# Two stacked attention layers with residual outputs over a batch of images

A Trainium2 kernel in Tile, and a series of changes to it. Each change is traced through the code, then its result is given.

For each of B = 4 images of N = 4096 tokens, `fast_path` runs two attention layers as a Python-unrolled list of `Step` objects, 128 per layer: 16 blocks of 8 in layer 0 and 8 blocks of 16 in layer 1. TensorE forms scores and value products in PSUM, with one slot per tag in `ps_main` and two slots of `side`; ScalarE and VectorE copy, split and sum the results, and DMAs move halves and outputs through DRAM. Side work is queued with `put(n, slot, ...)` and issued in slot "a" or "b" of step n, while `later_sums` queues VectorE sums with a step limit for each. Dependencies between tiles and the release of slots are tracked automatically, and from step `MANUAL_FROM` the code enters `tc.manual_schedule()`. At the end the range tests are counted into `off`, and `general_path` runs if the count is not zero.

## The inputs

The reference program's inputs, by name, type and shape:

~~~text
x: float32 [4, 64, 64, 256]
L0_conv_Wq: float32 [256, 32]
L0_conv_bq: float32 [32]
L0_conv_Wk: float32 [256, 32]
L0_conv_bk: float32 [32]
L0_conv_Wv: float32 [256, 256]
L0_conv_bv: float32 [256]
L0_conv_gamma: float32 []
L1_conv_Wf: float32 [256, 32]
L1_conv_bf: float32 [32]
L1_conv_Wg: float32 [256, 32]
L1_conv_bg: float32 [32]
L1_conv_Wh: float32 [256, 128]
L1_conv_bh: float32 [128]
L1_conv_Wo: float32 [128, 256]
L1_conv_bo: float32 [256]
~~~

## The kernel

This version passes the check below. Parts that the changes do not touch are left out, as marked.

~~~python
from contextlib import ExitStack
import concourse.bass as bass
import concourse.tile as tile
from concourse import mybir
from concourse.masks import make_identity
from concourse._compat import with_exitstack
F32 = mybir.dt.float32
F32R = mybir.dt.float32r
I32 = mybir.dt.int32
AF = mybir.ActivationFunctionType
ALU = mybir.AluOpType
AX = mybir.AxisListType
P = 128
QB = 512
QB0 = 256
NT = QB // P
S = 32
DOWN = 2.0**-13
EPS = 2.0**-12
UP = 2.0**12
AHEAD = 3
OUT_AT = (9, 10, 12, 13)
LAST_OUT_AT = (5, 6, 7, 8)
MOVED_AT = 1
KEEP, AHEAD_OF = 3, 1.0
Q_AHEAD = 6
VALUES_FROM = {7: 7 * 16 + 5, 6: 6 * 16 + 9}
VALUES_AT = [(0, ())] + [(2 * j - 2, (3, 7)) for j in range(1, 6)] + [(10, (1, 5, 9)), (13, (1, 5, 9))]
WIDE = 8
MANUAL_FROM = 8
SPLIT1 = (0, 2, 4, 6, 8, 10, 12, 14)
MOVED_LAST = (2, 3, 4, 5, 6, 7, 8)
WHOLE_LAST = (12, 14)
MOVED_IMAGE = (2, 3, 5, 6, 8, 9, 11, 12)
MOVED_SUMS = (3, 5, 7, 9, 11, 14)
SUM_MIN, SUM_MAX, VALUE_MAX, GAMMA_MAX = 2.0**-64, 2.0**96, 2.0**16, 2.0**14
def general_path(tc, x, w0, w1, wo, bo, gamma, out):
    nc = tc.nc
    B, N, C = x.shape
    NCC, NB, NI = C // P, N // QB, N // (2 * P)
    D = w0[0].shape[1]
    CV = (w0[4].shape[1], w1[4].shape[1])
    with ExitStack() as ctx:
        const = ctx.enter_context(tc.tile_pool(name="g_const", bufs=1))
        data = ctx.enter_context(tc.tile_pool(name="g_data", bufs=1))
        work = ctx.enter_context(tc.tile_pool(name="g_work", bufs=2))
        ps_st = ctx.enter_context(tc.tile_pool(name="g_ps_st", bufs=2, space=bass.MemoryType.PSUM))
        ps_acc = ctx.enter_context(tc.tile_pool(name="g_ps_acc", bufs=1, space=bass.MemoryType.PSUM))
        ps_side = ctx.enter_context(tc.tile_pool(name="g_ps_side", bufs=2, space=bass.MemoryType.PSUM))
        ident = const.tile([P, P], F32, name="g_ident")
        make_identity(nc, ident)
        ones = const.tile([P, P], F32, name="g_ones")
        nc.vector.memset(ones, 1.0)
        sel = const.tile([P, P], F32, name="g_sel")
# ... lines 55 to 58 left out
        for l, (q_w, q_b, k_w, k_b, v_w, v_b) in enumerate((w0, w1)):
# ... lines 60 to 62 left out
            ):
                w_sb = const.tile([P, NCC, P], F32, name=f"g_w{what}{l}")
                nc.vector.memset(w_sb, 0.0)
                b_sb = const.tile([P, 1], F32, name=f"g_b{what}{l}")
# ... lines 67 to 73 left out
            v_sb = const.tile([P, NCC, CV[l]], F32, name=f"g_wv{l}")
            nc.sync.dma_start(v_sb, v_w.rearrange("(c p) d -> p c d", p=P))
            wv.append(v_sb)
            vb_sb = const.tile([P, CV[l]], F32, name=f"g_bv{l}")
            nc.sync.dma_start(vb_sb, v_b.partition_broadcast(P))
            bv.append(vb_sb)
        wo_sb = const.tile([P, C], F32, name="g_wo")
        nc.sync.dma_start(wo_sb, wo)
        bo_sb = const.tile([P, C], F32, name="g_bo")
        nc.sync.dma_start(bo_sb, bo.partition_broadcast(P))
        gamma_sb = const.tile([P, 1], F32, name="g_gamma")
        nc.sync.dma_start(gamma_sb, gamma.partition_broadcast(P))
        def side_psum(name):
            return ps_side.tile([P, QB], F32, tag="g_side", name=name)
        with tc.For_i(0, B, 1, name="g_images") as b:
            xT = []
            for j in range(NB):
                x_nat = work.tile([P, NT, C], F32, tag="g_x_nat", name=f"g_x_nat_{j}")
                src = x[bass.ds(b, 1), j * QB : (j + 1) * QB, :].rearrange("b (t p) c -> p (b t) c", p=P)
                nc.sync.dma_start(x_nat, src)
                xT.append(data.tile([P, NCC, QB], F32, tag="g_xT", bufs=NB, name=f"g_xT_{j}"))
# ... lines 95 to 99 left out
            for l in range(2):
                q_t, k_t, v_t = [], [], []
                for j in range(NB):
                    for dst, w_sb, b_sb, what in ((q_t, wq[l], bq[l], "q"), (k_t, wk[l], bk[l], "k")):
                        dst.append(data.tile([P, QB], F32, tag=f"g_{what}", bufs=NB, name=f"g_{what}_{l}_{j}"))
# ... lines 105 to 108 left out
                    v_t.append(data.tile([P, NT, CV[l]], F32, tag=f"g_v{l}", bufs=NB, name=f"g_v_{l}_{j}"))
# ... lines 110 to 117 left out
                for j in range(NB):
                    m8 = work.tile([P, NT, NB], F32, tag="g_m8", name=f"g_m8_{l}_{j}")
                    diag = work.tile([P, NT, P], F32, tag="g_diag", name=f"g_diag_{l}_{j}")
                    for t in range(NT):
# ... lines 122 to 128 left out
                        m = work.tile([P, 1], F32, tag="g_m", name=f"g_m_{l}_{j}_{t}")
# ... lines 130 to 134 left out
                    acc = ps_acc.tile([P, NCC, QB], F32, tag="g_acc", name=f"g_acc_{l}_{j}")
                    p_sum = work.tile([P, 2, QB], F32, tag="g_p_sum", name=f"g_p_sum_{l}_{j}")
                    for i in range(NI):
                        st = ps_st.tile([P, 2, QB], F32, tag="g_st", name=f"g_st_{l}_{j}_{i}")
# ... lines 139 to 145 left out
                        p = work.tile([P, 2, QB], F32, tag="g_p", name=f"g_p_{l}_{j}_{i}")
# ... lines 147 to 164 left out
                    r = work.tile([P, QB], F32, tag="g_r", name=f"g_r_{l}_{j}")
                    nc.vector.reciprocal(r, ps)
                    o_sb = work.tile([P, NCC, QB], F32, tag="g_o", name=f"g_o_{l}_{j}")
# ... lines 168 to 173 left out
                    y = work.tile([P, NT, C], F32, tag="g_y", name=f"g_y_{j}")
# ... lines 175 to 186 left out
def fast_path(ctx: ExitStack, tc: tile.TileContext, x, w0, w1, wo, bo, gamma, out, off):
    nc = tc.nc
    B, N, C = x.shape
    NCC = C // P
    NB = N // QB
    D = w0[0].shape[1]
    CV = (w0[4].shape[1], w1[4].shape[1])
    W = C + 2
    assert C == 2 * P and CV == (C, P) and D == 32 and N % QB == 0
    G = (4, 2)
    NQ = (N // QB0, N // QB)
    NI = (N // (G[0] * P), N // (G[1] * P))
    NS = QB0 // P
    NH = N // QB0
    split = [[l == 0 or i in SPLIT1 for i in range(NI[l])] for l in range(2)]
    V1 = NI[1] - sum(split[1])
    PER_LAYER = NQ[0] * NI[0]
    PER_IMAGE = 2 * PER_LAYER
    assert NQ[1] * NI[1] == PER_LAYER
    const = ctx.enter_context(tc.tile_pool(name="const", bufs=1))
    data = ctx.enter_context(tc.tile_pool(name="data", bufs=1))
    work = ctx.enter_context(tc.tile_pool(name="work", bufs=2))
    dram = ctx.enter_context(tc.tile_pool(name="dram", bufs=1, space=bass.MemoryType.DRAM))
    ps_main = ctx.enter_context(tc.tile_pool(name="ps_main", bufs=1, space=bass.MemoryType.PSUM))
    ps_side = ctx.enter_context(tc.tile_pool(name="ps_side", bufs=2, space=bass.MemoryType.PSUM))
    turned = {}
    def load_squares(key, tokens):
        t = work.tile([P, NCC, QB0], F32, tag="squares", bufs=2, name="squares_" + "_".join(map(str, key)))
        for c in range(NCC):
            for a in range(P // S):
                ch = c * P + a * S
                nc.sync.dma_start(
                    t[a * S : (a + 1) * S, c, :].rearrange("j (b i) -> j b i", i=S),
                    tokens[:, ch : ch + S].rearrange("(b j) i -> j b i", j=S),
                )
        turned[key] = t
    def load_half(b, h):
        if b < B and h < NH:
            load_squares((b, 0, h), x[b, h * QB0 : (h + 1) * QB0, :])
    rows = {}
    LEAD_BUFS = sum(split[1])
    LEAD = V1 // NS
    def load_first(h):
        if h < NH:
            tiles = []
            for n in range(h * NS, (h + 1) * NS):
                tiles.append(data.tile([P, C], F32, tag="v1", bufs=V1, name=f"x_nat_{n}"))
                nc.sync.dma_start(tiles[-1], x[0, n * P : (n + 1) * P, :])
            rows[0, 0, h] = (tiles, ident)
    ident = work.tile([P, NT, QB0], F32, tag="moved", bufs=1, name="ident")[:, 0, :P]
    for h in range(LEAD):
        load_first(h)
    make_identity(nc, ident)
    ident_dram = dram.tile([P, P], F32, name="ident_dram")
    nc.sync.dma_start(ident_dram, ident)
    ones = const.tile([P, 1], F32, name="ones")
    nc.vector.memset(ones, 1.0)
    inverse = const.tile([P, 2, B * N // P], F32, name="inverse")
    seen_v = const.tile([P, 2, B * NH], F32, name="seen_v")
    down = const.tile([P, 1], F32, name="down")
    nc.vector.memset(down, -DOWN)
    nc.vector.memset(seen_v, 0.0)
    wqk, bqk, wv = [], [], []
    bv1 = const.tile([P, 1], F32, name="bv1")
    gamma_sb = const.tile([P, 1], F32, name="gamma")
    wo_sb = const.tile([P, C], F32, name="wo")
    for l, (q_w, q_b, k_w, k_b, v_w, v_b) in enumerate((w0, w1)):
        queue = (nc.scalar, nc.gpsimd)[l]
        w_sb = work.tile([P, NCC, 2 * D], F32, tag="small", bufs=4, name=f"wqk_whole{l}")
        b_sb = const.tile([P, 1], F32, name=f"bqk{l}")
# ... lines 257 to 259 left out
        w_parts = const.tile([P, NCC, 4 * D], F32R, name=f"wqk{l}")
        high, low = w_parts[:, :, : 2 * D], w_parts[:, :, 2 * D :]
        nc.scalar.copy(high, w_sb)
        nc.vector.tensor_sub(low, w_sb, high.bitcast(F32))
        wqk.append(w_parts)
        bqk.append(b_sb)
        v_sb = const.tile([P, NCC, CV[l]], F32, name=f"wv{l}")
# ... lines 267 to 271 left out
    def side_psum(name):
        return ps_side.tile([P, QB], F32, tag="side", name=name)
    v0 = []
    for j in range(NB):
        forms = {}
        for what, col in (("h", 1.0), ("l", 0.0), ("d", -EPS)):
            t = const.tile([P, NT, W], F32R, tag=f"v0{what}_{j}", name=f"v0{what}_{j}")
# ... lines 279 to 282 left out
    bias = dram.tile([2, C], F32, name="bias")
    def bias_unit():
        rows = work.tile([P, C], F32, tag="small", bufs=4, name="bias_v")
        nc.sync.dma_start(rows, w0[5].partition_broadcast(P))
        nc.vector.tensor_scalar(rows, rows, gamma_sb, None, ALU.mult)
        nc.sync.dma_start(bias[0:1, :], rows[0:1, :])
        wide_bias = work.tile([P, P], F32, tag="small", bufs=4, name="wide_bias")
        nc.vector.memset(wide_bias, 1.0)
        nc.vector.tensor_scalar(wide_bias, wide_bias, bv1, None, ALU.mult)
        ps = side_psum("ps_bias")[:, :C]
        nc.tensor.matmul(ps, wide_bias, wo_sb, start=True, stop=True)
        rows = work.tile([P, C], F32, tag="small", bufs=4, name="bias_o")
        nc.sync.dma_start(rows, bo.partition_broadcast(P))
        nc.vector.tensor_add(rows, rows, ps)
        nc.sync.dma_start(bias[1:2, :], rows[0:1, :])
    xT, x_parts, k_t, v_t, stored = {}, {}, {}, {}, {}
    qk_dram, x1_dram, xT_dram = {}, {}, {}
    q_t, moved_sums, first_p, later_sums, v_whole = {}, {}, [], [], {}
    todo = {}
    now = [-1]
    def put(n, slot, *stages):
        todo.setdefault((n, slot), []).extend(stages)
    def transpose_stages(b, l, h):
        key = (b, l, h)
        lead = b == l == 0 and h % 2 == 1
        def turn():
            tag = "v1_parts" if lead else "xT"
            xT[key] = data.tile([P, NCC, QB0], F32, tag=tag, bufs=LEAD_BUFS if lead else 1, name=f"xT_{b}_{l}_{h}")
            if key in rows:
                tiles, unit = rows.pop(key)
                ps = side_psum(f"psx_{b}_{l}_{h}").rearrange("p (c n) -> p c n", c=NCC)
                for c in range(NCC):
                    for t in range(NS):
                        nc.tensor.transpose(ps[:, c, t * P : (t + 1) * P], tiles[t][:, c * P : (c + 1) * P], unit)
                nc.scalar.copy(xT[key], ps)
            else:
                nc.vector.transpose(
                    xT[key].rearrange("p c n -> p (c n)"), turned[key].rearrange("p c n -> p (c n)")
                )
        def cut():
            x_parts[key] = [
                (data if lead else work).tile(
                    [P, NCC, QB0],
                    F32R,
                    tag="v1_parts" if lead else "squares",
                    bufs=LEAD_BUFS if lead else 2,
                    name=f"x{what}_{b}_{l}_{h}",
                )
                for what in "hl"
            ]
            nc.scalar.copy(x_parts[key][0], xT[key])
        def rest():
            nc.vector.tensor_sub(x_parts[key][1], xT[key], x_parts[key][0].bitcast(F32))
            if b == l == 0:
                load_first(h + LEAD)
        return turn, cut, rest
    def qk_stages(b, l, h):
# ... lines 340 to 344 left out
        t = {}
        def multiply():
            t["ps"] = side_psum(f"psqk_{b}_{l}_{h}")[:, :QB0]
            for c in range(NCC):
                for n in range(2):
                    nc.tensor.matmul(
                        t["ps"],
                        wqk[l][:, c, :],
                        x_parts[key][n][:, c, :],
                        start=(c == n == 0),
                        stop=(c == NCC - 1 and n == 1),
                    )
        def take():
            t["parts"] = data.tile(
                [P, QB0],
                F32R,
                tag="v1_parts" if lead else "qk_parts",
                bufs=LEAD_BUFS if lead else 1,
                name=f"qk_parts_{b}_{l}_{h}",
            )
            nc.scalar.copy(t["parts"][bottom, :].bitcast(F32), t["ps"][top, :])
        def add():
            whole = t["parts"][bottom, :].bitcast(F32)
            nc.vector.scalar_tensor_tensor(whole, t["ps"][bottom, :], bqk[l][bottom, :], whole, ALU.add, ALU.add)
        def cut():
            nc.scalar.copy(t["parts"][top, :], t["parts"][bottom, :].bitcast(F32))
        def rest():
            parts = t["parts"]
            nc.vector.tensor_sub(parts[bottom, :], parts[bottom, :].bitcast(F32), parts[top, :].bitcast(F32))
            if part == 0:
                qk_dram[b, l, j] = dram.tile([2, 2, D, QB], F32, name=f"qk_dram_{b}_{l}_{j}")
            nc.sync.dma_start(qk_dram[b, l, j].rearrange("h w d n -> (h w d) n")[:, cols], parts.bitcast(F32))
            if part == 1:
                stored[b, l, j] = now[0]
            if b == l == 0:
                near = parts.rearrange("(h w d) n -> h w d n", h=2, w=2)
                load_k(b, l, j, cols, near)
                if h == 0:
                    load_q(b, l, j, cols, near)
        return multiply, take, add, cut, rest
    def v_stages(b, l, h):
        key = (b, l, h)
        j, part = divmod(h, 2)
        t = {}
        cut_v = split[l][h if l == 1 else 0]
        def multiply():
            t["ps"] = ps = side_psum(f"psv_{b}_{l}_{h}")[:, : NS * CV[l]].rearrange("p (t c) -> p t c", c=CV[l])
            for n in range(NS):
                for c in range(NCC):
                    nc.tensor.matmul(
                        ps[:, n, :],
                        xT[key][:, c, n * P : (n + 1) * P],
                        wv[l][:, c, :],
                        start=(c == 0),
                        stop=(c == NCC - 1),
                    )
        def take():
            ps = t["ps"]
            seen = seen_v[:, l, b * NH + h : b * NH + h + 1]
            if cut_v:
                if l == 0:
                    tiles = slice(part * NS, (part + 1) * NS)
                    t["forms"] = [v0[j][what][:, tiles, :C] for what in ("h", "l", "d")]
                else:
                    v = data.tile([P, 3 * NS, P], F32R, tag="v1_parts", bufs=sum(split[1]), name=f"v_{b}_{h}")
                    t["forms"] = [v[:, n * NS : (n + 1) * NS, :] for n in range(3)]
                    v_t[b, h] = dict(zip("hld", t["forms"]))
                if b == B - 1 and h in WHOLE_LAST and l == 1:
                    v_whole[h] = (
                        const.tile([P, G[1], P], F32, tag=kept_whole, name=f"v_whole_{h}")
                        if h == NH - 2
                        else work.tile([P, G[1], P], F32, tag="moved", bufs=1, name=f"v_whole_{h}")
# ... lines 417 to 420 left out
            else:
                v_t[b, h] = data.tile([P, G[1], P], F32, tag="v1", bufs=V1, name=f"v_{b}_{h}")
                nc.scalar.copy(v_t[b, h], ps)
                nc.scalar.activation(ps, ps, AF.Abs, accum_out=seen)
        def rest():
            if cut_v:
                high, low, d = t["forms"]
                nc.vector.scalar_tensor_tensor(d, high.bitcast(F32), -1.0 - EPS, t["ps"], ALU.mult, ALU.add)
                nc.vector.scalar_tensor_tensor(low, d.bitcast(F32), UP, high.bitcast(F32), ALU.mult, ALU.add)
        return multiply, take, rest
    def project_stages(b, l, h):
        return transpose_stages(b, l, h), qk_stages(b, l, h), v_stages(b, l, h)
    def load_rows(dst, parts, which, order):
        for n, h in enumerate(order):
            nc.gpsimd.dma_start(dst[n * D : (n + 1) * D, :], parts[h, which])
    def load_q(b, l, j, cols=slice(0, QB), parts=None):
        if (b, l, j) not in q_t:
            q_t[b, l, j] = data.tile([P, QB], F32R, tag="q", bufs=2, name=f"q_{b}_{l}_{j}")
        parts = qk_dram[b, l, j].bitcast(F32R) if parts is None else parts
        load_rows(q_t[b, l, j][:, cols], parts, 0, (0, 0, 1, 1))
    def load_k(b, l, j, cols=slice(0, QB), parts=None):
        if (b, l, j) not in k_t:
            k_t[b, l, j] = data.tile([P, QB], F32R, tag="k", bufs=NB, name=f"k_{b}_{l}_{j}")
        parts = qk_dram[b, l, j].bitcast(F32R) if parts is None else parts
        load_rows(k_t[b, l, j][:, cols], parts, 1, (0, 1, 0, 1))
    def nothing():
        pass
# ... lines 448 to 454 left out
    def wide(name, until, dtype=F32):
        step = now[0] % PER_IMAGE - PER_LAYER
        until_step = until - (now[0] - now[0] % PER_IMAGE) - PER_LAYER
        def may_have(k):
            if isinstance(k, int):
                return True
            if isinstance(k, str):
                return step >= 0 and now[0] // PER_IMAGE == B - 1
            if dtype != F32R or step < 0:
                return False
            return now[0] // PER_IMAGE == B - 1 or until_step < VALUES_FROM[k[0]]
# ... lines 466 to 470 left out
        if isinstance(which, str):
            return const.tile([P, NT, QB0], dtype, tag=which, name=name)
        if not isinstance(which, int):
            return v0[which[0]][which[1]][:, :, :C]
        return work.tile([P, NT, QB0], dtype, tag=f"wide{which}", bufs=1, name=name)
    def small(name):
        return work.tile([P, C], F32, tag="small", bufs=4, name=name)
    class Step:
        def __init__(self, b, l, j, i):
            self.n = b * PER_IMAGE + l * PER_LAYER + j * NI[l] + i
            self.b, self.l, self.j, self.i = b, l, j, i
            self.first, self.last = i == 0, i == NI[l] - 1
            self.split = split[l][i]
            self.of_last = self.n >= last_block
            if self.of_last and i in WHOLE_LAST:
                self.split = False
            self.late = b == B - 1 and l == 1
            self.moved = MOVED_LAST if self.of_last else MOVED_IMAGE if self.late else MOVED_SUMS
            self.key = f"{b}_{l}_{j}_{i}"
        def scores(self):
# ... lines 491 to 496 left out
            st = ps_main.tile([P, G[l], n], F32, tag=tag, name=f"st_{self.key}")
# ... lines 498 to 517 left out
        def move_sum(self):
            b, j, i = self.b, self.j, self.i
            if self.l == 1 and i in self.moved:
                order, both = self.moved.index(i), 1 + self.late
                if order < both:
                    tag = accumulators[2 * (j % 2) + order] if self.late else "moved"
                    pool = const if self.late else work
                    moved_sums[b, j, order] = pool.tile(
# ... lines 526 to 532 left out
        def cut_low(self):
            if self.split:
                self.low = wide(f"low_{self.key}", self.n + 0.7, F32R)
                nc.vector.tensor_sub(self.low, self.p, self.high.bitcast(F32))
        def cut_both(self):
            if self.split:
                self.d = wide(f"d_{self.key}", self.n + (1.0 if self.l == 0 else 1.9), F32R)
                nc.vector.scalar_tensor_tensor(
                    self.d, self.low.bitcast(F32), -UP, self.high.bitcast(F32), ALU.mult, ALU.add
                )
        def add_up(self, p_sum):
            if self.l == 0 or self.i in self.moved:
                return
            kept = [i for i in range(NI[1]) if i not in self.moved]
            if self.i == kept[0]:
                first_p.append(self.p)
                return
            def issue():
                other = first_p.pop(0) if self.i == kept[1] else p_sum
                nc.vector.tensor_add(p_sum, other, self.p)
            later_sums.append((1.15, self.n + (KEEP if self.n < last_block else 0), issue, f"p_{self.key}"))
        def products_first(self, acc, s, what):
# ... lines 555 to 558 left out
            for g in range(G[0]):
# ... lines 560 to 565 left out
                )
        def products_second(self, acc, parts, halves=(slice(0, QB // QB0),), between=None):
            v = v_t[self.b, self.i]
            if self.of_last and self.i in v_whole:
                v = v_whole[self.i]
            last_split = max(i for i in SPLIT1 if not (self.of_last and i in WHOLE_LAST))
            for part in parts:
                p, v_part, which, first, last = {
                    "h": lambda: (self.high, v["h"], 0, self.i == SPLIT1[0], False),
                    "l": lambda: (self.low, v["l"], 0, False, self.i == last_split),
                    "d": lambda: (self.d, v["d"], 1, False, False),
                    "whole": lambda: (self.p, v, 1, self.i == 1, self.last),
                }[part]()
                for cols in halves:
                    if between and cols is not halves[0]:
                        between()
                    for g in range(G[1]):
                        nc.tensor.matmul(
                            acc[which].rearrange("p (a n) -> p a n", n=QB0)[:, cols, :],
                            v_part[:, g, :],
                            p[:, g * NS : (g + 1) * NS, :][:, cols, :],
                            start=first and g == 0,
                            stop=last and g == G[1] - 1 and cols is halves[-1],
                        )
    def out_rows(b, j, s):
        row = j * QB0 + s * P
        return out[b, row : row + P, :]
    def take_first(b, j, acc, o, s):
        o.append(work.tile([P, W], F32, tag="o", name=f"o_{b}_{j}_{s}"))
        nc.scalar.activation(o[s], acc[2 * s][:, :W], AF.Copy, scale=1.0 + EPS)
    def end_first(b, j, acc, o, n_next):
        key = f"{b}_{j}"
        for s in range(NS):
            nc.vector.tensor_add(o[s], o[s], acc[2 * s + 1][:, :W])
        jj, part = divmod(j, QB // QB0)
        x_old = x_res.pop((b, j))
        def residual(s):
            def issue():
                n = (b * N + j * QB0) // P + s
                g = work.tile([P, 1], F32, tag="g", name=f"g_{key}_{s}")
                nc.vector.reciprocal(inverse[:, 0, n : n + 1], o[s][:, C : C + 1])
                nc.vector.tensor_mul(g, inverse[:, 0, n : n + 1], gamma_sb)
                x_new = small(f"x1_{key}_{s}")
                if j == NQ[0] - 1:
                    if s == 0:
                        rows[b, 1, NH - 1] = ([], idents.pop(b))
                    rows[b, 1, NH - 1][0].append(x_new)
                nc.vector.scalar_tensor_tensor(x_new, o[s][:, :C], g, x_old[s], ALU.mult, ALU.add)
                if part == 0 and s == 0:
                    x1_dram[b, jj] = dram.tile([QB, C], F32, name=f"x1_dram_{b}_{jj}")
                row = part * QB0 + s * P
                if j < NQ[0] - 1:
                    nc.sync.dma_start(x1_dram[b, jj][row : row + P, :], x_new)
                nc.gpsimd.dma_start(out_rows(b, j, s), x_new, accum_op=ALU.add)
            return issue
        if j < NQ[0] - 1:
            put(n_next + 1, "b", residual(0))
            put(n_next + 2, "b", residual(1))
        else:
            put(n_next, "a", residual(0))
            put(n_next, "b", residual(1))
    def take_first_two(b, j, acc):
        o = []
        for h in range(QB // QB0):
            o.append(work.tile([P, W], F32, tag="o", name=f"o_{b}_{j}_{h}"))
            nc.scalar.activation(o[h][:, :QB0], acc[0][:, h * QB0 : (h + 1) * QB0], AF.Copy, scale=1.0 + EPS)
        return o
    def end_second(b, j, acc, p_sum, o, n_next):
        key = f"{b}_{j}"
        sums = [None]
        def add_moved():
            nc.vector.tensor_add(p_sum, p_sum, moved_sums[b, j, 0])
        def fold():
            sums[0] = work.tile([P, QB], F32, tag="sums", bufs=1, name=f"sums_{key}")
            nc.vector.tensor_add(sums[0].rearrange("p (a n) -> p a n", n=QB0), p_sum[:, :NS, :], p_sum[:, NS:, :])
        wait = j < NQ[1] - 1
        if not wait:
            while later_sums:
                later_sums.pop(0)[2]()
        for h in range(QB // QB0):
            nc.vector.tensor_add(o[h][:, :QB0], o[h][:, :QB0], acc[1][:, h * QB0 : (h + 1) * QB0])
        def output(t):
            tok = slice(t * P, (t + 1) * P)
            n = (b * N + j * QB) // P + t
            held = {}
            def multiply():
                held["ps"] = ps = side_psum(f"pso_{key}_{t}")
                part = o[t // NS][:, t % NS * P : (t % NS + 1) * P]
                nc.tensor.matmul(ps[:, :C], part, wo_sb, start=True, stop=True)
                nc.tensor.matmul(ps[:, C : C + 1], sums[0][:, tok], ones[:, :1], start=True, stop=True)
            def divide():
                nc.vector.reciprocal(inverse[:, 1, n : n + 1], held["ps"][:, C : C + 1])
            def give():
                y = small(f"y_{key}_{t}")
                nc.scalar.activation(y, held["ps"][:, :C], AF.Copy, scale=inverse[:, 1, n : n + 1])
                row = j * QB + t * P
                nc.gpsimd.dma_start(out[b, row : row + P, :], y, accum_op=ALU.add)
            return multiply, divide, give
        out_at = (1, 2, 3, 4) if not wait else OUT_AT if n_next < last_block else LAST_OUT_AT
        if wait:
            put(n_next + MOVED_AT, "b", lambda: later_sums.append((1.15, n_next + MOVED_AT + 3, add_moved, None)))
            put(n_next + MOVED_AT, "b", lambda: later_sums.append((0.6, n_next + MOVED_AT + 4, fold, f"p_sum_{b}_{j}")))
        else:
            put(n_next, "b", add_moved, fold)
        for t in range(NT):
            multiply, divide, give = output(t)
            at = n_next + out_at[t]
            put(at, "b", multiply)
            put(at + 1, "a", divide)
            put(at + 1, "b", give)
    ending = {}
    def load_last_rows():
        ending["x"] = []
        for h in range(QB // QB0):
            t = work.tile([P, NS, C], F32, tag="squares", bufs=2, name=f"x_last_{h}")
            row = N - QB + h * QB0
            nc.sync.dma_start(t, out[B - 1, row : row + QB0, :].rearrange("(s p) c -> p s c", p=P))
            ending["x"] += [t[:, n, :] for n in range(NS)]
    def last_sums(p_sum):
        for p in (steps[-2].p, moved_sums[B - 1, NQ[1] - 1, 0], steps[-1].p):
            nc.vector.tensor_add(p_sum, p_sum, p)
        ending["sums"] = sums = work.tile([P, QB], F32, tag="sums", bufs=1, name="sums_last")
        nc.vector.tensor_add(sums.rearrange("p (a n) -> p a n", n=QB0), p_sum[:, :NS, :], p_sum[:, NS:, :])
    def last_denominators():
        ps = side_psum("ps_last")
        for t in range(NT):
            nc.tensor.matmul(
                ps[:, t : t + 1], ending["sums"][:, t * P : (t + 1) * P], ones[:, :1], start=True, stop=True
            )
        nc.vector.reciprocal(inverse[:, 1, -NT:], ps[:, :NT])
    def last_range():
        in_range(inverse[:, 1, :])
        nc.vector.tensor_scalar(low, low, size, 1.0, ALU.mult, ALU.is_lt)
    def count_off():
        count = side_psum("count")[:1, :1]
        nc.tensor.matmul(count, ones, low, start=True, stop=True)
        nc.scalar.copy(off, count)
    def last_outputs(acc, o):
        halves = range(QB // QB0)
        ps = [ps_main.tile([P, 2, QB], F32, tag=("st", "pair")[h], name=f"pso_last_{h}") for h in halves]
        for h in halves:
            nc.vector.tensor_add(o[h][:, :QB0], o[h][:, :QB0], acc[1][:, h * QB0 : (h + 1) * QB0])
            for s in range(NS):
                nc.tensor.matmul(ps[h][:, s, :C], o[h][:, s * P : (s + 1) * P], wo_sb, start=True, stop=True)
        for t in range(NT):
            n = B * N // P - NT + t
            h, s = divmod(t, NS)
            y = ending["x"][t]
            nc.vector.scalar_tensor_tensor(y, ps[h][:, s, :C], inverse[:, 1, n : n + 1], y, ALU.mult, ALU.add)
            row = N - QB + t * P
            nc.sync.dma_start(out[B - 1, row : row + P, :], y)
            if t == 0:
                last_range()
                count_off()
    def run(stages):
        for u in stages:
            u()
    x_res = {}
    lead = [project_stages(0, 0, h) for h in range(2 * AHEAD)]
    run([u for x in lead[:2] for u in x[0]])
    for h in range(2 * AHEAD):
        run(lead[h][1] + lead[h][2])
        run([u for x in lead[h + 2 : h + 3] for u in x[0]])
    steps = [Step(b, l, j, i) for b in range(B) for l in range(2) for j in range(NQ[l]) for i in range(NI[l])]
    where = {(s.b, s.l, s.j, s.i): n for n, s in enumerate(steps)}
    def put_all(n, at, stages):
        for where, stage in zip(at.split(), stages):
            put(n + int(where[:-1]), where[-1], stage)
    def put_half(n, b, h, at):
        (turn, cut, rest), qk, v = project_stages(b, 1, h)
        load = nothing if h == NH - 1 else lambda: load_squares((b, 1, h), x1_rows(b, h))
        put_all(n, at, (load, turn, cut, rest, qk[0], qk[1], qk[2], qk[3], qk[4], v[0], v[1], v[2]))
    def put_next(n, b, h, at):
        (turn, cut, rest), qk, v = project_stages(b, 0, h)
        def keep():
            turn()
            xT_dram[b, h] = dram.tile([P, NCC, QB0], F32, name=f"xT_dram_{b}_{h}")
            nc.sync.dma_start(xT_dram[b, h], xT[b, 0, h])
        load = lambda: load_half(b, h)
        put_all(n, at, (load, keep, cut, rest, qk[0], qk[1], qk[2], qk[3], qk[4]))
    def put_values(m, b, h):
        v = v_stages(b, 0, h)
        def fetch():
            xT[b, 0, h] = work.tile([P, NCC, QB0], F32, tag="squares", bufs=2, name=f"xT_again_{b}_{h}")
            nc.sync.dma_start(xT[b, 0, h], xT_dram[b, h])
        put(m - 2, "b", fetch)
        put(m, "b", v[0])
        put(m + 1, "a", v[1])
        put(m + 1, "b", v[2])
    idents = {}
    def load_ident(b):
        idents[b] = work.tile([P, QB], F32, tag="sums", bufs=1, name=f"ident_{b}")[:, :P]
        nc.sync.dma_start(idents[b], ident_dram)
    def plan(n, b, l, j):
        if l == 0 and j == NQ[0] // 2:
            put(n, "b", lambda: load_ident(b))
        if l == 0 and j >= 1:
            put_half(n, b, j - 1, "3b 5b 5b 6b 7b 8a 8b 8b 9b 8b 9a 11b")
            if b + 1 < B:
                put_next(n, b + 1, j - 1, "0b 1b 1b 2b 3b 4a 4b 4b 5b")
        if l == 1:
            if j == 0:
                put_half(n, b, NH - 1, "2b 3a 3b 4a 5b 6a 6b 6b 7a 7b 8a 8b")
            if b + 1 < B:
                if j == 0:
                    put_next(n, b + 1, NH - 1, "9b 11a 11b 12a 13b 14a 14b 14b 15b")
                else:
                    first, at = VALUES_AT[j]
                    for k, m in enumerate(at):
                        put_values(n + m, b + 1, first + k)
    def x1_rows(b, h):
        jj, part = divmod(h, QB // QB0)
        return x1_dram[b, jj][part * QB0 : (part + 1) * QB0, :]
    steps[0].scores()
    steps[1].scores()
    steps[0].cut_low()
    beyond = Step(B, 0, 0, 0)
    beyond.scores, beyond.split = nothing, False
    keys = [(b, l, j) for b in range(B) for l in range(2) for j in range(NB)][NB:]
    acc, p_sum, o = None, None, []
    tensor_clock, vector_clock = 0.0, 0.0
    put(1, "b", bias_unit)
    size = const.tile([P, 1], F32, name="size")
    low = const.tile([P, 1], F32, name="low")
    def in_range(sums_inverse):
        n = sums_inverse.shape[-1]
        good = small("good")[:, :n]
        nc.vector.tensor_scalar(good, sums_inverse, 1.0 / SUM_MAX, None, ALU.is_ge)
        nc.vector.scalar_tensor_tensor(good, sums_inverse, 1.0 / SUM_MIN, good, ALU.is_le, ALU.mult)
        nc.vector.tensor_reduce(low, good, AX.X, ALU.min)
    def sizes():
        nc.vector.tensor_mul(size, gamma_sb, gamma_sb)
        nc.vector.tensor_scalar(size, size, GAMMA_MAX**2, None, ALU.is_le)
        nc.vector.tensor_scalar(seen_v, seen_v, VALUE_MAX, None, ALU.is_le)
        nc.vector.tensor_reduce(low, seen_v, AX.XY, ALU.min)
        nc.vector.tensor_mul(size, size, low)
        in_range(inverse[:, 0, :])
        nc.vector.tensor_mul(size, size, low)
    put(last_block - 5 * NI[1] + 5, "b", sizes)
    put(last_block + 10, "b", load_last_rows)
    for n, s in enumerate(steps):
        if s.first:
            plan(n, s.b, s.l, s.j)
    ordered = ExitStack()
    for n, s in enumerate(steps):
        now[0] = n
        b, l, j = s.b, s.l, s.j
        if n == last_block:
            tc.mark_branch_hint_location("in_range", "LikelyTaken", mybir.ALL_ENGINES)
        if n == MANUAL_FROM:
            ordered.enter_context(tc.manual_schedule())
        if s.first:
            o = []
            acc = [ps_main.tile([P, QB], F32, tag=f"acc{a}", name=f"acc{a}_{b}_{l}_{j}") for a in range(2)]
            if l == 0:
                pair = ps_main.tile([P, 2, QB], F32, tag="pair", name=f"acc_pair_{b}_{j}")
                acc += [pair[:, a, :] for a in range(2)]
            if l == 1:
                p_sum = wide(f"p_sum_{b}_{j}", n + NI[1] + MOVED_AT + 2.5)
# ... lines 825 to 835 left out
        if ahead is not None and ahead.first:
            k = (ahead.b, ahead.l, ahead.j * (QB0, QB)[ahead.l] // QB)
            if k not in q_t:
                load_q(*k)
        if b == l == j == 0 and s.i == 5:
            load_q(0, 0, 0, slice(QB0, QB), qk_dram[0, 0, 0].bitcast(F32R)[:, :, :, QB0:])
        after, later = (steps[n + k] if n + k < len(steps) else beyond for k in (1, 2))
        early = []
        if b == l == j == 0 and s.i + AHEAD < NB:
            early = [project_stages(0, 0, 2 * (s.i + AHEAD) + k) for k in range(2)]
            run([u for x in early for u in x[0]])
        run(todo.pop((n, "a"), []))
# ... lines 848 to 850 left out
            after.cut_low()
        else:
            cost = 1.9 if s.split else 2.2
            tensor_clock += cost + 1.7 * (b + 1 < B and s.i in (3, 7)) + 0.63 * (j > 0 and s.i in OUT_AT)
            vector_clock = max(vector_clock, tensor_clock - cost)
            s.cut_both()
            after.cut_low()
            vector_clock += 1.15 * (s.split + after.split)
            if n < len(steps) - 2:
                s.add_up(p_sum)
        if l == 1:
            if n == len(steps) - 2:
                while later_sums:
                    later_sums.pop(0)[2]()
                last_sums(p_sum)
            if s.last:
                o = take_first_two(b, j, acc)
            if s.first and j == 0:
                s.products_second(acc, ("h", "l"))
            later.scores()
            run(todo.pop((n, "b"), []))
            while later_sums and (later_sums[0][1] <= n or vector_clock + later_sums[0][0] <= tensor_clock + AHEAD_OF):
                took, _, issue, _ = later_sums.pop(0)
                issue()
                vector_clock += took
            behind = steps[n - 1] if not s.first and steps[n - 1].split else None
            if s.last and behind:
                behind.products_second(acc, ("d",))
            if n == len(steps) - 1:
                halves = [slice(k, k + 1) for k in range(QB // QB0)]
                s.products_second(acc, ("whole",), halves, last_denominators)
            elif not (s.first and j == 0):
                s.products_second(acc, ("h", "l") if s.split else ("whole",))
            if not s.last and behind:
                behind.products_second(acc, ("d",))
            if n == len(steps) - 1:
                last_outputs(acc, o)
# ... lines 888 to 909 left out
def tile_two_attention_layers(tc: tile.TileContext, *args):
    nc = tc.nc
    with tc.tile_pool(name="flag", bufs=1) as pool:
        off = pool.tile([1, 1], I32, name="off")
        fast_path(tc, *args, off)
        flag = nc.values_load(off[0:1, 0:1], min_val=0, max_val=4 * P, skip_runtime_bounds_check_because="a count")
        with tc.If(flag < 1, preferred_fallthrough_block=False, label="in_range") as usual:
            pass
        with usual.Else():
            general_path(tc, *args)
_INS = [
# ... lines 921 to 924 left out
def kernel(**inputs):
# ... lines 926 to 930 left out
    for name in _INS:
# ... lines 932 to 935 left out
        a[name] = nc.dram_tensor(f"in_{name}", v.shape, mybir.dt.from_np(v.dtype), kind="ExternalInput").ap()
    shape = inputs["x"].shape
    out = nc.dram_tensor("out", shape, F32, kind="ExternalOutput").ap()
# ... lines 939 to 954 left out
~~~

## The check

Each version is built for the chip and then run in the instruction-level simulator with its race detector on. The run must end, and the outputs must be finite and agree with the reference within bounds. A version can fail by a data race (a PSUM bank conflict among them), a semaphore race, a deadlock, NaN or inf, wrong values, a read of memory that it has not written, or a refusal by the build. The simulator fills memory that was never written with NaN and refuses most reads of bytes that still belong to an earlier tile. Tile gives a tile its slot at its first write; tiles of one tag take their slots in the order in which the code first writes them, while other ready work may be reordered; a deadlock over slots is found when the kernel is built.

## Change 1, to the kernel above

~~~diff
--- before.py
+++ after.py
@@ -302,6 +302,10 @@
     now = [-1]
     def put(n, slot, *stages):
         todo.setdefault((n, slot), []).extend(stages)
+    def lead_psum(key, name, tag):
+        if key < (0, 0, 2 * AHEAD):
+            return ps_main.tile([P, QB], F32, tag=tag, name=name)
+        return side_psum(name)
     def transpose_stages(b, l, h):
         key = (b, l, h)
         lead = b == l == 0 and h % 2 == 1
@@ -310,7 +314,7 @@
             xT[key] = data.tile([P, NCC, QB0], F32, tag=tag, bufs=LEAD_BUFS if lead else 1, name=f"xT_{b}_{l}_{h}")
             if key in rows:
                 tiles, unit = rows.pop(key)
-                ps = side_psum(f"psx_{b}_{l}_{h}").rearrange("p (c n) -> p c n", c=NCC)
+                ps = lead_psum(key, f"psx_{b}_{l}_{h}", f"acc{h % 2}").rearrange("p (c n) -> p c n", c=NCC)
                 for c in range(NCC):
                     for t in range(NS):
                         nc.tensor.transpose(ps[:, c, t * P : (t + 1) * P], tiles[t][:, c * P : (c + 1) * P], unit)
@@ -601,7 +605,7 @@
         x_old = x_res.pop((b, j))
         def residual(s):
             def issue():
-                n = (b * N + j * QB0) // P + s
+                n = j * NS + s
                 g = work.tile([P, 1], F32, tag="g", name=f"g_{key}_{s}")
                 nc.vector.reciprocal(inverse[:, 0, n : n + 1], o[s][:, C : C + 1])
                 nc.vector.tensor_mul(g, inverse[:, 0, n : n + 1], gamma_sb)
@@ -636,7 +640,7 @@
         def add_moved():
             nc.vector.tensor_add(p_sum, p_sum, moved_sums[b, j, 0])
         def fold():
-            sums[0] = work.tile([P, QB], F32, tag="sums", bufs=1, name=f"sums_{key}")
+            sums[0] = data.tile([P, QB], F32, tag="xT", bufs=1, name=f"sums_{key}")
             nc.vector.tensor_add(sums[0].rearrange("p (a n) -> p a n", n=QB0), p_sum[:, :NS, :], p_sum[:, NS:, :])
         wait = j < NQ[1] - 1
         if not wait:
~~~

The change puts the first lead transposes in the `acc0` and `acc1` slots, indexes the first layer's `inverse` columns by `j * NS + s`, and moves the folded `sums` into the `xT` slot. Two things are to be checked: whether `sums` and the transposed halves hold the single `xT` slot at disjoint times, and whether every column of `inverse[:, 0, :]` that `in_range` reads has been written.

The tag `xT` has one slot in `data`. In layer 1 the halves use it in block 0 only: `put_half` turns at "3a" and its value product reads at "7b", then `put_next` turns at "11a" and its `rest` reads at "12a". Later blocks take their values from `xT_again`, tag `squares`. The layer's first `fold` comes at step 17 or later, and its tile is last read at n_next + 13. After an image's last block `fold` runs at layer 0's step 0 and the products at steps 1 to 4, while the next turn is at step 9 at the earliest. The uses are disjoint.

`inverse` is allocated as `[P, 2, B * N // P]`, which is 4 * 4096 / 128 = 128 columns per layer. `residual` writes column `n = j * NS + s`, with j from 0 to 15 and s from 0 to 1, so each image writes the same columns 0 to 31.

`sizes` then calls `in_range(inverse[:, 0, :])`, and `nc.vector.tensor_scalar(good, sums_inverse, ...)` reads all 128. Columns 32 to 127 were not written. On a chip the test would judge leftover bytes.

Verdict: it reads memory that it has not written, or goes out of bounds.

Result: the version read memory that it had not written, or went out of bounds.

~~~text
RuntimeError: Attempt to read data for sbuf tensor inverse_101 (id: 17) accessed memory that's partially uninitialized
~~~

## Change 2, to the kernel above

~~~diff
--- before.py
+++ after.py
@@ -701,22 +701,22 @@
         nc.tensor.matmul(count, ones, low, start=True, stop=True)
         nc.scalar.copy(off, count)
     def last_outputs(acc, o):
-        halves = range(QB // QB0)
-        ps = [ps_main.tile([P, 2, QB], F32, tag=("st", "pair")[h], name=f"pso_last_{h}") for h in halves]
-        for h in halves:
+        for h in range(QB // QB0):
             nc.vector.tensor_add(o[h][:, :QB0], o[h][:, :QB0], acc[1][:, h * QB0 : (h + 1) * QB0])
+            if h == 0:
+                last_range()
+            ps = ps_main.tile([P, 2, QB], F32, tag=("st", "pair")[h], name=f"pso_last_{h}")
             for s in range(NS):
-                nc.tensor.matmul(ps[h][:, s, :C], o[h][:, s * P : (s + 1) * P], wo_sb, start=True, stop=True)
-        for t in range(NT):
-            n = B * N // P - NT + t
-            h, s = divmod(t, NS)
-            y = ending["x"][t]
-            nc.vector.scalar_tensor_tensor(y, ps[h][:, s, :C], inverse[:, 1, n : n + 1], y, ALU.mult, ALU.add)
-            row = N - QB + t * P
-            nc.sync.dma_start(out[B - 1, row : row + P, :], y)
-            if t == 0:
-                last_range()
-                count_off()
+                nc.tensor.matmul(ps[:, s, :C], o[h][:, s * P : (s + 1) * P], wo_sb, start=True, stop=True)
+                if h == s == 0:
+                    count_off()
+            for s in range(NS):
+                t = h * NS + s
+                n = B * N // P - NT + t
+                y = ending["x"][t]
+                nc.vector.scalar_tensor_tensor(y, ps[:, s, :C], inverse[:, 1, n : n + 1], y, ALU.mult, ALU.add)
+                row = N - QB + t * P
+                nc.sync.dma_start(out[B - 1, row : row + P, :], y)
     def run(stages):
         for u in stages:
             u()
@@ -791,8 +791,10 @@
         n = sums_inverse.shape[-1]
         good = small("good")[:, :n]
         nc.vector.tensor_scalar(good, sums_inverse, 1.0 / SUM_MAX, None, ALU.is_ge)
-        nc.vector.scalar_tensor_tensor(good, sums_inverse, 1.0 / SUM_MIN, good, ALU.is_le, ALU.mult)
+        nc.vector.tensor_scalar(sums_inverse, sums_inverse, 1.0 / SUM_MIN, None, ALU.is_le)
+        nc.vector.tensor_mul(good, good, sums_inverse)
         nc.vector.tensor_reduce(low, good, AX.X, ALU.min)
+        nc.vector.tensor_mul(size, size, low)
     def sizes():
         nc.vector.tensor_mul(size, gamma_sb, gamma_sb)
         nc.vector.tensor_scalar(size, size, GAMMA_MAX**2, None, ALU.is_le)
@@ -800,9 +802,9 @@
         nc.vector.tensor_reduce(low, seen_v, AX.XY, ALU.min)
         nc.vector.tensor_mul(size, size, low)
         in_range(inverse[:, 0, :])
-        nc.vector.tensor_mul(size, size, low)
     put(last_block - 5 * NI[1] + 5, "b", sizes)
-    put(last_block + 10, "b", load_last_rows)
+    put(last_block + 12, "b", lambda: in_range(inverse[:, 1, :-NT]))
+    put(last_block + 12, "b", load_last_rows)
     for n, s in enumerate(steps):
         if s.first:
             plan(n, s.b, s.l, s.j)
@@ -877,8 +879,8 @@
             if s.last and behind:
                 behind.products_second(acc, ("d",))
             if n == len(steps) - 1:
-                halves = [slice(k, k + 1) for k in range(QB // QB0)]
-                s.products_second(acc, ("whole",), halves, last_denominators)
+                last_denominators()
+                s.products_second(acc, ("whole",), (slice(0, 1), slice(1, 2)))
             elif not (s.first and j == 0):
                 s.products_second(acc, ("h", "l") if s.split else ("whole",))
             if not s.last and behind:
~~~

The change runs the last block's outputs half by half, moves its denominators and range test earlier, and makes `in_range` write a comparison into its argument and multiply `low` into `size`. Two things are to be checked: whether every column of `inverse` that `in_range` overwrites has had its last use as a reciprocal, and whether `low` holds the result of every test when `count_off` reads it.

`last_denominators` writes the last block's reciprocals into `inverse[:, 1, -NT:]`, columns 124 to 127 of 128. `sizes` overwrites row 0 when layer 0 has finished, and the call at last_block + 12 overwrites columns 0 to 123, whose last `give` is at last_block + 9. Those columns have had their use.

`last_range` still passes `inverse[:, 1, :]`, and `last_outputs` now calls it at h == 0, before any y. Inside, `nc.vector.tensor_scalar(sums_inverse, sums_inverse, 1.0 / SUM_MIN, None, ALU.is_le)` replaces columns 124 to 127 by 1.0 where they are in range. Only afterwards does `scalar_tensor_tensor` read `inverse[:, 1, n : n + 1]`, for t from 0 to 3. The tracked dependency makes it read the new content, so all 512 tokens of the last block are scaled by 1.0 and not by one over their sum.

`low` is sound: each `in_range` multiplies it into `size`, `last_range` forms `low * size < 1.0`, and `count_off` reads it afterwards. Columns already turned to 1.0 pass again, so `off` stays zero and the undivided outputs of the last image are kept.

Verdict: it gives wrong values.

Result: the version gave wrong values.

~~~text
output 0 (4, 64, 64, 256): relative error 3.099e+21 (under 2e-2 is asked for); farthest at (3, 59, 27, 83): 1.9166474057934826e+24 for 3.3817005157470703
~~~

## Change 3, to the kernel above

~~~diff
--- before.py
+++ after.py
@@ -302,6 +302,10 @@
     now = [-1]
     def put(n, slot, *stages):
         todo.setdefault((n, slot), []).extend(stages)
+    def lead_psum(key, name, tag):
+        if key < (0, 0, 2 * AHEAD):
+            return ps_main.tile([P, QB], F32, tag=tag, name=name)
+        return side_psum(name)
     def transpose_stages(b, l, h):
         key = (b, l, h)
         lead = b == l == 0 and h % 2 == 1
@@ -310,7 +314,7 @@
             xT[key] = data.tile([P, NCC, QB0], F32, tag=tag, bufs=LEAD_BUFS if lead else 1, name=f"xT_{b}_{l}_{h}")
             if key in rows:
                 tiles, unit = rows.pop(key)
-                ps = side_psum(f"psx_{b}_{l}_{h}").rearrange("p (c n) -> p c n", c=NCC)
+                ps = lead_psum(key, f"psx_{b}_{l}_{h}", f"acc{h % 2}").rearrange("p (c n) -> p c n", c=NCC)
                 for c in range(NCC):
                     for t in range(NS):
                         nc.tensor.transpose(ps[:, c, t * P : (t + 1) * P], tiles[t][:, c * P : (c + 1) * P], unit)
~~~

The change places the PSUM tiles of the first six halves' transposes in `ps_main` under the tags `acc0` and `acc1` instead of in `ps_side`. Two things are to be checked: whether each such tile has been copied to `xT` before the next tile of its tag is first written, the block accumulators included, and whether `lead_psum` selects only transposes issued before those accumulators' first writes.

`ps_main` has one slot per tag, and a `[P, QB]` fp32 tile is 2 KiB per partition, the same as an accumulator. `f"acc{h % 2}"` sends halves 0, 2 and 4 to `acc0` and halves 1, 3 and 5 to `acc1`. In `turn`, four transposes of 128 columns fill the 512, and `nc.scalar.copy(xT[key], ps)` reads them at once. Halves 0 and 1 are turned first; iteration h then runs the q, k and value stages of half h before it turns h + 2. The copy of half h therefore stands before the next write of its tag. For half 2 or 4 the copy also needs the one `xT` slot, whose previous holder was last read by the value product of the iteration just run, so no circle forms. All six turns precede the main loop that creates `acc`, and one tag's tiles are first written in code order.

`key < (0, 0, 2 * AHEAD)` compares with (0, 0, 6), so it holds for halves 0 to 5 of image 0, layer 0. The loop's `early` halves are `2 * (s.i + AHEAD) + k`, from 6 to 15, and take `side_psum`, as does half 15 of each layer 1; every other turn runs on VectorE without PSUM.

Verdict: it passes the check.

Result: the version passed the check.

## Change 4, on top of change 3

~~~diff
--- before.py
+++ after.py
@@ -392,7 +392,7 @@
         t = {}
         cut_v = split[l][h if l == 1 else 0]
         def multiply():
-            t["ps"] = ps = side_psum(f"psv_{b}_{l}_{h}")[:, : NS * CV[l]].rearrange("p (t c) -> p t c", c=CV[l])
+            t["ps"] = ps = lead_psum(key, f"psv_{b}_{l}_{h}", "pair")[:, : NS * CV[l]].rearrange("p (t c) -> p t c", c=CV[l])
             for n in range(NS):
                 for c in range(NCC):
                     nc.tensor.matmul(
~~~

The change places the value products of the first six halves in the `pair` slot of `ps_main` instead of in `ps_side`. Two things are to be checked: whether `take` and `rest` finish reading each `psv` tile before the next `pair` tile, the accumulators of the first block included, is first written, and whether one `[P, QB]` tile holds all the columns that `multiply` writes.

`pair` has one slot. In layer 0 every entry of `split[0]` is true, so `cut_v` holds: `take` uses the product through `ps = t["ps"]`, and `rest` reads it once more when it forms `d`; its second instruction reads only `d` and `high`. `run(lead[h][1] + lead[h][2])` issues `multiply`, `take` and `rest` of half h before iteration h + 1 reaches its own `multiply`. The results go to `v0`, constant tiles with a tag for each form and j, so these readers wait for no slot that a later `pair` tile holds. The accumulators `acc_pair` are created in the main loop, after all six halves, and halves 6 to 15 fail `key < (0, 0, 2 * AHEAD)` and take `side_psum`.

`NS * CV[0]` is 2 * 256 = 512 columns, which is `QB`: 2 KiB, one bank, inside a slot sized for `[P, 2, QB]`. The two groups n = 0 and n = 1 share that bank. The loop over c is the inner one, so group 0 has both its products before group 1 starts. A start clears written bits but not data, as the Trainium skill's page "PSUM — Partial Sum Buffer" states, so group 0's sums stand.

Verdict: it passes the check.

Result: the version passed the check.

## Change 5, to the kernel above

~~~diff
--- before.py
+++ after.py
@@ -701,22 +701,22 @@
         nc.tensor.matmul(count, ones, low, start=True, stop=True)
         nc.scalar.copy(off, count)
     def last_outputs(acc, o):
-        halves = range(QB // QB0)
-        ps = [ps_main.tile([P, 2, QB], F32, tag=("st", "pair")[h], name=f"pso_last_{h}") for h in halves]
-        for h in halves:
+        for h in range(QB // QB0):
             nc.vector.tensor_add(o[h][:, :QB0], o[h][:, :QB0], acc[1][:, h * QB0 : (h + 1) * QB0])
+            if h == 0:
+                last_range()
+            ps = ps_main.tile([P, 2, QB], F32, tag=("st", "pair")[h], name=f"pso_last_{h}")
             for s in range(NS):
-                nc.tensor.matmul(ps[h][:, s, :C], o[h][:, s * P : (s + 1) * P], wo_sb, start=True, stop=True)
-        for t in range(NT):
-            n = B * N // P - NT + t
-            h, s = divmod(t, NS)
-            y = ending["x"][t]
-            nc.vector.scalar_tensor_tensor(y, ps[h][:, s, :C], inverse[:, 1, n : n + 1], y, ALU.mult, ALU.add)
-            row = N - QB + t * P
-            nc.sync.dma_start(out[B - 1, row : row + P, :], y)
-            if t == 0:
-                last_range()
-                count_off()
+                nc.tensor.matmul(ps[:, s, :C], o[h][:, s * P : (s + 1) * P], wo_sb, start=True, stop=True)
+                if h == s == 0:
+                    count_off()
+            for s in range(NS):
+                t = h * NS + s
+                n = B * N // P - NT + t
+                y = ending["x"][t]
+                nc.vector.scalar_tensor_tensor(y, ps[:, s, :C], inverse[:, 1, n : n + 1], y, ALU.mult, ALU.add)
+                row = N - QB + t * P
+                nc.sync.dma_start(out[B - 1, row : row + P, :], y)
     def run(stages):
         for u in stages:
             u()
@@ -789,10 +789,12 @@
     low = const.tile([P, 1], F32, name="low")
     def in_range(sums_inverse):
         n = sums_inverse.shape[-1]
-        good = small("good")[:, :n]
+        good = work.tile([P, NCC, QB0], F32, tag="squares", bufs=2, name="good")[:, 0, :n]
         nc.vector.tensor_scalar(good, sums_inverse, 1.0 / SUM_MAX, None, ALU.is_ge)
-        nc.vector.scalar_tensor_tensor(good, sums_inverse, 1.0 / SUM_MIN, good, ALU.is_le, ALU.mult)
+        nc.vector.tensor_scalar(sums_inverse, sums_inverse, 1.0 / SUM_MIN, None, ALU.is_le)
+        nc.vector.tensor_mul(good, good, sums_inverse)
         nc.vector.tensor_reduce(low, good, AX.X, ALU.min)
+        nc.vector.tensor_mul(size, size, low)
     def sizes():
         nc.vector.tensor_mul(size, gamma_sb, gamma_sb)
         nc.vector.tensor_scalar(size, size, GAMMA_MAX**2, None, ALU.is_le)
@@ -800,9 +802,9 @@
         nc.vector.tensor_reduce(low, seen_v, AX.XY, ALU.min)
         nc.vector.tensor_mul(size, size, low)
         in_range(inverse[:, 0, :])
-        nc.vector.tensor_mul(size, size, low)
     put(last_block - 5 * NI[1] + 5, "b", sizes)
-    put(last_block + 10, "b", load_last_rows)
+    put(last_block + 12, "b", lambda: in_range(inverse[:, 1, :-NT]))
+    put(last_block + 12, "b", load_last_rows)
     for n, s in enumerate(steps):
         if s.first:
             plan(n, s.b, s.l, s.j)
@@ -877,8 +879,8 @@
             if s.last and behind:
                 behind.products_second(acc, ("d",))
             if n == len(steps) - 1:
-                halves = [slice(k, k + 1) for k in range(QB // QB0)]
-                s.products_second(acc, ("whole",), halves, last_denominators)
+                last_denominators()
+                s.products_second(acc, ("whole",), (slice(0, 1), slice(1, 2)))
             elif not (s.first and j == 0):
                 s.products_second(acc, ("h", "l") if s.split else ("whole",))
             if not s.last and behind:
~~~

The change runs the last outputs half by half with an earlier range test, moves `good` to the `squares` tag, and lets `in_range` write a comparison into its argument. Two things are to be checked: whether every column of `inverse` that `in_range` overwrites has had its last use as a reciprocal, and whether each `good` finds a `squares` slot free beside the tiles of `load_last_rows`.

`last_denominators` writes reciprocals into `inverse[:, 1, -NT:]`, columns 124 to 127. `sizes` and the call at last_block + 12 overwrite only used columns: row 0, and columns 0 to 123 of row 1, last read at last_block + 9. `last_range`, however, passes `inverse[:, 1, :]` before any y is formed, so the last four columns would become comparison results and the outputs would be wrong. That fault needs a run; a slot deadlock is found at the build, so it is met first.

`squares` has two slots. At last_block + 12 that call's `good` ends with `tensor_reduce`, and then `load_last_rows` fills both slots with `x_last_0` and `x_last_1`. Their tiles are the y operands, in use until `scalar_tensor_tensor` and the stores of t = 0 to 3.

`last_range()` asks for another `good` before the first y, with zero slots free. Its first write waits for an `x_last` slot. The in-place comparison must follow the read of `inverse` that fills `good`. Each y reads `inverse` after that comparison, and the `x_last` slots are released only after y. The circle is closed.

Verdict: it deadlocks.

Result: the version deadlocked.

~~~text
DeadlockException: Deadlock detected!
Tile good_34019 (needed by I-34020, InstTensorScalarPtr from kernel.py::793) is waiting for a slot of tag 'squares' of pool 'work' (bufs=2); all of that tag's slots are held by x_last_0_33982, x_last_1_33984.
If the tiles on a line above must be live at the same time, raise bufs= for their tag or give some of them another tag.
  line 943, in kernel: with tile.TileContext(nc) as tc:
~~~
